# A change to a kernel

A Trainium2 kernel in Tile for eight cores. Each change is traced through the code before it is run; then its result is given, and at the end why.

## The inputs

From the reference program:

~~~python
kernel_name = 'mk_adaln_d1_jaxref_r4_08ee38'
~~~

The reference program's inputs, by name, type and shape, before any split over the cores:

~~~text
L0_attn_x: bfloat16 [4, 1024, 256]
L0_attn_wq: bfloat16 [256, 256]
L0_attn_bq: bfloat16 [256]
L0_attn_wk: bfloat16 [256, 256]
L0_attn_bk: bfloat16 [256]
L0_attn_wv: bfloat16 [256, 256]
L0_attn_bv: bfloat16 [256]
L0_attn_wg: bfloat16 [256, 256]
L0_attn_bg: bfloat16 [256]
L0_attn_wo: bfloat16 [256, 256]
L0_attn_bo: bfloat16 [256]
L0_attn_wd: bfloat16 [16, 256]
L0_attn_bd: bfloat16 [16]
L0_attn_gamma: bfloat16 [256]
L0_attn_beta: bfloat16 [256]
L0_ffn_norm_weight: bfloat16 [256]
L0_ffn_router_w: bfloat16 [8, 256]
L0_ffn_sw1: bfloat16 [256, 1024]
L0_ffn_sb1: bfloat16 [1024]
L0_ffn_sw2: bfloat16 [1024, 256]
L0_ffn_sb2: bfloat16 [256]
L0_ffn_ew1: bfloat16 [8, 256, 1024]
L0_ffn_eb1: bfloat16 [8, 1024]
L0_ffn_ew2: bfloat16 [8, 1024, 256]
L0_ffn_eb2: bfloat16 [8, 256]
L0_c: bfloat16 [4, 256]
L0_wmod: bfloat16 [256, 1536]
~~~

## The kernel

This version passes the check below.

~~~python
import math
from contextlib import ExitStack
import ml_dtypes
import numpy as np
import concourse.bass as bass
import concourse.tile as tile
from concourse import mybir
from concourse.replica_groups import get_cc_xor_peer_info
from concourse.kernels.custom_comms.mesh import tile_mesh_allgather_device
F32 = mybir.dt.float32
BF = mybir.dt.bfloat16
I32 = mybir.dt.int32
U32 = mybir.dt.uint32
ACTF = mybir.ActivationFunctionType
ALU = mybir.AluOpType
AX = mybir.AxisListType
GROUPS = [list(range(8))]
BATCH = ("core_a", "core_b")
L_MIN = 1e-30
L_MAX = 1e30
ALPHA = 0.95
def input_shard_spec():
    d = {"L0_c": (BATCH, None), "L0_attn_x": (BATCH, None, None)}
    for n in ("wq", "wk", "wv", "wg", "wd"):
        d["L0_attn_" + n] = ("hbm", None)
    for n in ("bq", "bk", "bv", "bg", "bd", "gamma", "beta"):
        d["L0_attn_" + n] = ("hbm",)
    return d
def _tables():
    p = np.arange(128)
    pad = np.zeros((128, 2, 2, 4, 32), np.float32)
    blk = np.zeros((128, 4), np.float32)
    for g in range(2):
        for j in range(4):
            for d in range(16):
                f = 16 * (4 * g + j)
                pad[f + d, g, 0, j, d] = 1.0
                if d % 2 == 0:
                    pad[f + d + 1, g, 1, j, d] = -1.0
                else:
                    pad[f + d - 1, g, 1, j, d] = 1.0
    kone = np.zeros((128, 1), np.float32)
    cos = np.zeros((4, 32, 1024))
    sin = np.zeros((4, 32, 1024))
    inv = 1.0 / 10000.0 ** (np.arange(0, 16, 2) / 16.0)
    ang = np.arange(1024)[None, :] * np.concatenate([inv, inv])[:, None]
    cos[:, 0:16] = np.cos(ang)
    sin[:, 0:16] = np.sin(ang)
    cos[:, 16:18] = 1.0
    losel = np.zeros((128, 1), np.float32)
    for j in range(4):
        blk[32 * j:32 * j + 16, j] = 1.0
        kone[32 * j + 16:32 * j + 18] = 1.0
    rope = np.concatenate([cos.reshape(128, 1024), sin.reshape(128, 1024)], 1).astype(ml_dtypes.bfloat16)
    small = np.concatenate([np.eye(128), np.ones((128, 128)), pad.reshape(128, -1), blk], 1).astype(ml_dtypes.bfloat16)
    dlt = (p[:, None] + 128 * np.arange(7)[None, :]).astype(np.float32)
    dpos4 = 4.0 * np.maximum(p[:, None] - p[None, :], 0)
    f32t = np.concatenate(
        [dlt, (128.0 - p)[:, None], kone, np.tile(np.arange(8.0), (128, 1)), dpos4, np.ones((128, 128)) / 16384.0], 1
    ).astype(np.float32)
    krow = (np.arange(1024)[None, :] - p[:, None]).astype(np.float32)
    return rope, small, f32t, krow
def kernel(tc, ins, outs):
    nc = tc.nc
    g_ = lambda n: ins["L0_" + n]
    out = outs[0]
    V, A, G, T = nc.vector, nc.scalar, nc.gpsimd, nc.tensor
    rope_np, small_np, f32_np, krow_np = _tables()
    rope_d = nc.inline_tensor(rope_np, name="tab_rope")
    small_d = nc.inline_tensor(small_np, name="tab_small")
    f32_d = nc.inline_tensor(f32_np, name="tab_f32")
    krow_d = nc.inline_tensor(krow_np, name="tab_krow")
    with (
        tc.tile_pool(name="const", bufs=1) as cp,
        tc.tile_pool(name="wts", bufs=1) as wp,
        tc.tile_pool(name="work", bufs=2) as sp,
        tc.tile_pool(name="psS", bufs=2, space=bass.MemoryType.PSUM) as psS,
        tc.tile_pool(name="psO", bufs=2, space=bass.MemoryType.PSUM) as psO,
        tc.tile_pool(name="psG", bufs=2, space=bass.MemoryType.PSUM) as psG,
        ExitStack() as stack,
    ):
        def gen(name, dtype=F32):
            return psG.tile([128, 512 if dtype == F32 else 1024], dtype, name=name, tag="gen")
        def big(name, dtype=F32):
            return psS.tile([128, 1024 if dtype == F32 else 2048], dtype, name=name, tag="S")
        pid = nc.sync.partition_id()
        par = pid & 1
        attn_scope = tc.tile_pool(name="attn", bufs=1)
        ap = attn_scope.__enter__()
        setup = tc.tile_pool(name="setup", bufs=1)
        up = setup.__enter__()
        xf = g_("attn_x")
        xt = up.tile([128, 8, 256], BF, name="xt")
        small = cp.tile([128, small_np.shape[1]], BF, name="small")
        f32t = cp.tile([128, f32_np.shape[1]], F32, name="f32t")
        ropet = ap.tile([128, 2, 1024], BF, name="ropet")
        wl = [up.tile([128, 256], BF, name=f"wl{i}") for i in range(4)]
        wmodA = up.tile([128, 2, 512], BF, name="wmodA")
        wmodB = up.tile([128, 2, 1024], BF, name="wmodB")
        cT = up.tile([128, 2], BF, name="cT")
        bqk = up.tile([128, 2], BF, name="bqk")
        wdl = up.tile([8, 256], BF, name="wdl")
        brow = ap.tile([128, 2, 128], BF, name="brow")
        bdr = up.tile([128, 8], BF, name="bdr")
        gbr = ap.tile([128, 2, 128], BF, name="gbr")
        def bcast(ap1d, n):
            return ap1d.unsqueeze(0).to_broadcast([n, ap1d.shape[0]])
        xflat = xf[:, :, :].rearrange("b t e -> (b t) e")
        for i in range(4):
            nc.sync.dma_start(out=xt[:, 2 * i:2 * i + 2, :], in_=xflat[256 * i:256 * i + 256, :].rearrange("(t p) e -> p t e", p=128))
        A.dma_start(out=small[:], in_=small_d[:, :])
        A.dma_start(out=wl[0][:], in_=g_("attn_wq")[:, :])
        A.dma_start(out=wl[1][:], in_=g_("attn_wk")[:, :])
        A.dma_start(out=cT[:], in_=g_("c")[:, :].rearrange("o (k p) -> p (o k)", p=128))
        A.dma_start(out=wmodA[:], in_=g_("wmod")[:, 0:512].rearrange("(k p) n -> p k n", p=128))
        for i, n in enumerate(("bq", "bk")):
            A.dma_start(out=bqk[:, i:i + 1], in_=g_("attn_" + n)[:].unsqueeze(1))
        nc.sync.dma_start(out=f32t[:], in_=f32_d[:, :])
        nc.sync.dma_start(out=ropet[:], in_=rope_d[:, :].rearrange("p (s t) -> p s t", s=2))
        nc.sync.dma_start(out=wl[2][:], in_=g_("attn_wv")[:, :])
        nc.sync.dma_start(out=wl[3][:], in_=g_("attn_wg")[:, :])
        nc.sync.dma_start(out=wdl[:], in_=g_("attn_wd")[:, :])
        nc.sync.dma_start(out=bdr[:], in_=bcast(g_("attn_bd")[:], 128))
        nc.sync.dma_start(out=brow[:, 0, :], in_=bcast(g_("attn_bv")[:], 128))
        nc.sync.dma_start(out=brow[:, 1, :], in_=bcast(g_("attn_bg")[:], 128))
        nc.sync.dma_start(out=wmodB[:], in_=g_("wmod")[:, 512:1536].rearrange("(k p) n -> p k n", p=128))
        nc.sync.dma_start(out=gbr[:, 0, :], in_=bcast(g_("attn_gamma")[:], 128))
        nc.sync.dma_start(out=gbr[:, 1, :], in_=bcast(g_("attn_beta")[:], 128))
        xo = cp.tile([128, 4, 256], BF, name="xo")
        nc.sync.dma_start(out=xo[:], in_=xflat[bass.ds(par * 512, 512), :].rearrange("(t p) e -> p t e", p=128))
        wol = cp.tile([128, 2, 2, 128], BF, name="wol")
        wo_v = g_("attn_wo")[:, :].rearrange("(t p) e -> p t e", p=128)
        for gg in range(2):
            off = par * 128 if gg == 0 else (1 - par) * 128
            nc.sync.dma_start(out=wol[:, :, gg, :], in_=wo_v[:, :, bass.ds(off, 128)])
        rwl = cp.tile([8, 256], BF, name="rwl")
        nc.sync.dma_start(out=rwl[:], in_=g_("ffn_router_w")[:, :])
        b1l = cp.tile([72, 128], BF, name="b1l")
        nc.sync.dma_start(out=b1l[0:64, :], in_=g_("ffn_eb1")[:, :].rearrange("e (j p) -> (e j) p", p=128))
        nc.sync.dma_start(out=b1l[64:72, :], in_=g_("ffn_sb1")[:].rearrange("(j p) -> j p", p=128))
        b2l = cp.tile([9, 256], BF, name="b2l")
        nc.sync.dma_start(out=b2l[0:8, :], in_=g_("ffn_eb2")[:, :])
        nc.sync.dma_start(out=b2l[8:9, :], in_=g_("ffn_sb2")[:].unsqueeze(0))
        nw = cp.tile([128, 256], BF, name="nw")
        nc.sync.dma_start(out=nw[:], in_=bcast(g_("ffn_norm_weight")[:], 128))
        bo = cp.tile([128, 256], BF, name="bo")
        nc.sync.dma_start(out=bo[:], in_=bcast(g_("attn_bo")[:], 128))
        w1 = wp.tile([128, 9, 2, 1024], BF, name="w1")
        w2 = wp.tile([128, 9, 8, 256], BF, name="w2")
        for e in [8] + list(range(8)):
            s1 = g_("ffn_sw1")[:, :] if e == 8 else g_("ffn_ew1")[e, :, :]
            s2 = g_("ffn_sw2")[:, :] if e == 8 else g_("ffn_ew2")[e, :, :]
            nc.sync.dma_start(out=w1[:, e, :, :], in_=s1.rearrange("(k p) n -> p k n", p=128))
            nc.sync.dma_start(out=w2[:, e, :, :], in_=s2.rearrange("(k p) n -> p k n", p=128))
        ident = small[:, 0:128]
        ones_bf = small[:, 128:256]
        pad = small[:, 256:768]
        blk = small[:, 768:772]
        dlt = f32t[:, 0:7]
        d128 = f32t[:, 7:8]
        kone = f32t[:, 8:9]
        iota8 = f32t[:, 9:17]
        dpos4 = f32t[:, 17:145]
        onesN = f32t[:, 145:273]
        A.preload_act_table_set("natural_log_exp_and_others")
        cst = cp.tile([128, 8], F32, name="cst")
        for j, v in enumerate((1e-5, 1e-8, -5.0 * math.log(2.0), 1e-30, 1.0)):
            V.memset(cst[:, j:j + 1], v)
        EPS5, EPS8, B5LN2, TINY, ONE = (cst[:, j:j + 1] for j in range(5))
        kTm = [[ap.tile([128, 1024], BF, name=f"kTm{g}{j}") for j in range(4)] for g in range(2)]
        qaug = [ap.tile([128, 8, 4, 32], BF, name=f"qaug{g}") for g in range(2)]
        v1 = ap.tile([128, 8, 8, 17], BF, name="v1")
        for j in range(4):
            V.memset(kTm[0][j][:], 0.0)
        V.memset(qaug[0][:], 0.0)
        G.memset(v1[:, :, :, 16:17], 1.0)
        for j in range(4):
            G.memset(kTm[1][j][:], 0.0)
        G.memset(qaug[1][:], 0.0)
        def rsqrt_act(dst, src, eps, n, scale=1.0, tag="rs"):
            t = sp.tile([128, n], F32, name=tag, tag=tag)
            A.activation(t[:], src, ACTF.Ln, bias=eps, scale=scale)
            A.activation(dst, t[:], ACTF.Exp, scale=-0.5)
        def sigmoid_act(dst, src, n, tag):
            t = sp.tile([128, n], F32, name=tag, tag=tag)
            V.tensor_scalar(t[:], src, -1.0, 40.0, ALU.mult, ALU.min)
            A.activation(t[:], t[:], ACTF.Exp)
            A.activation(t[:], t[:], ACTF.Ln, bias=ONE)
            A.activation(dst, t[:], ACTF.Exp, scale=-1.0)
        sg = up.tile([128, 2], F32, name="sg")
        sigmoid_act(sg[:], cT[:], 2, "sgc")
        scT = up.tile([128, 2], BF, name="scT")
        V.tensor_tensor(scT[:], cT[:], sg[:], ALU.mult)
        scB = up.tile([128, 2, 128], BF, name="scB")
        V.tensor_copy(scB[:], scT[:].unsqueeze(2).to_broadcast([128, 2, 128]))
        WT = [ap.tile([128, 2, 512], BF, name=f"WT{i}") for i in range(2)]
        def make_WT(i):
            for k in range(2):
                pw = gen("pw")
                T.matmul(pw[:], wl[i][:, 128 * k:128 * k + 128], pad, start=True, stop=True)
                A.activation(WT[i][:, k, :], pw[:], ACTF.Copy)
        make_WT(0)
        pm = gen("pm")
        for ch in range(4):
            for k in range(2):
                T.matmul(pm[:, ch:ch + 1], wmodA[:, k, 128 * ch:128 * ch + 128], scT[:, k:k + 1], start=(ch == 0 and k == 0), stop=(k == 1), skip_group_check=True)
        for i in range(4):
            T.matmul(pm[:, 8 + 2 * i:10 + 2 * i], pad[:, 128 * i:128 * i + 128], bqk[:], start=False, stop=True, skip_group_check=True)
        sac = cp.tile([128, 4], F32, name="sac")
        V.tensor_copy(sac[:, 0:2], pm[:, 0:2])
        V.tensor_scalar(sac[:, 2:4], pm[:, 2:4], 1.0, None, ALU.add)
        bcol = cp.tile([128, 4, 2], F32, name="bcol")
        V.tensor_copy(bcol[:].rearrange("p a b -> p (a b)"), pm[:, 8:16])
        for g in range(2):
            V.tensor_tensor(bcol[:, 2 * g, 1:2], bcol[:, 2 * g, 1:2], kone, ALU.add)
        pv = gen("pv", BF)
        for k in range(2):
            for i in range(2):
                T.transpose(pv[:, 256 * k + 128 * i:256 * k + 128 * i + 128], wl[2 + i][:, 128 * k:128 * k + 128], ident)
            T.transpose(pv[:, 512 + 8 * k:520 + 8 * k], wdl[:, 128 * k:128 * k + 128], ident[0:8, 0:8])
        WvgT = ap.tile([128, 2, 256], BF, name="WvgT")
        V.tensor_copy(WvgT[:].rearrange("p k n -> p (k n)"), pv[:, 0:512])
        wdT = up.tile([128, 2, 8], BF, name="wdT")
        V.tensor_copy(wdT[:].rearrange("p k n -> p (k n)"), pv[:, 512:528])
        xh = up.tile([128, 8, 256], BF, name="xh")
        stt = up.tile([128, 8, 6], F32, name="stt")
        mv = up.tile([128, 8, 2], F32, name="mv")
        rstd = up.tile([128, 8], F32, name="rstd")
        hT = ap.tile([128, 2, 1024], BF, name="hT")
        for hf in range(2):
            for t in range(4 * hf, 4 * hf + 4):
                V.bn_stats(stt[:, t, :], xt[:, t, :])
            for t in range(4 * hf, 4 * hf + 4):
                V.bn_aggr(mv[:, t, :], stt[:, t, :])
            rsqrt_act(rstd[:, 4 * hf:4 * hf + 4], mv[:, 4 * hf:4 * hf + 4, 1], EPS5, 4, tag="rs1")
        make_WT(1)
        for hf in range(2):
            for t in range(4 * hf, 4 * hf + 4):
                V.tensor_scalar(xh[:, t, :], xt[:, t, :], mv[:, t, 0:1], rstd[:, t:t + 1], ALU.subtract, ALU.mult)
            for k in range(2):
                px = gen("px", BF)
                for t in range(4):
                    T.transpose(px[:, 128 * t:128 * t + 128], xh[:, 4 * hf + t, 128 * k:128 * k + 128], ident)
                dst = hT[:, k, 512 * hf:512 * hf + 512]
                if k == 0:
                    A.activation(dst, px[:, 0:512], ACTF.Identity, scale=sac[:, 2 + k:3 + k], bias=sac[:, k:k + 1])
                else:
                    V.tensor_scalar(dst, px[:, 0:512], sac[:, 2 + k:3 + k], sac[:, k:k + 1], ALU.mult, ALU.add)
        QT = [ap.tile([128, 1024], BF, name=f"QT{g}") for g in range(2)]
        QTa = [ap.tile([128, 1024], BF, name=f"QTa{g}") for g in range(2)]
        nm = [ap.tile([128, 8, 4], F32, name=f"nm{g}") for g in range(2)]
        ksq = [ap.tile([128, 2], F32, name=f"ksq{g}") for g in range(2)]
        def proj_half(g, i, hf, fast):
            sl = slice(512 * hf, 512 * hf + 512)
            pp = big("pp") if fast else None
            pps = [pp[:, 0:512], pp[:, 512:1024]] if fast else [gen("pp0")[:], gen("pp1")[:]]
            for r in range(2):
                for k in range(2):
                    T.matmul(pps[r], WT[i][:, k, 256 * g + 128 * r:256 * g + 128 * r + 128], hT[:, k, sl], start=(k == 0), stop=(k == 1))
            t1 = sp.tile([128, 512], BF, name="t1", tag="t1")
            t2 = sp.tile([128, 512], BF, name="t2", tag="t2")
            if fast:
                t0 = sp.tile([128, 512], BF, name="t0", tag="t0")
                A.activation(t0[:], pps[0], ACTF.Identity, bias=bcol[:, 2 * g, i:i + 1])
                V.scalar_tensor_tensor(t2[:], pps[1], bcol[:, 2 * g + 1, i:i + 1], ropet[:, 1, sl], ALU.add, ALU.mult)
                (V if i == 0 else G).tensor_tensor(t1[:], t0[:], ropet[:, 0, sl], ALU.mult)
            else:
                V.scalar_tensor_tensor(t1[:], pps[0], bcol[:, 2 * g, i:i + 1], ropet[:, 0, sl], ALU.add, ALU.mult)
                V.scalar_tensor_tensor(t2[:], pps[1], bcol[:, 2 * g + 1, i:i + 1], ropet[:, 1, sl], ALU.add, ALU.mult)
            if i == 0:
                V.tensor_tensor(QT[g][:, sl], t1[:], t2[:], ALU.add)
            else:
                for j in range(4):
                    r = slice(32 * j, 32 * j + 32)
                    eng = G if fast and j > 0 else V
                    eng.tensor_tensor(kTm[g][j][r, sl], t1[r, :], t2[r, :], ALU.add)
                junk = sp.tile([128, 512], BF, name="junk", tag="junk", bufs=1)
                src = t0 if fast else t1
                if fast:
                    A.activation(junk[:], src[:], ACTF.Square, accum_out=ksq[g][:, hf:hf + 1])
                else:
                    V.scalar_tensor_tensor(junk[:], src[:], 1.0, src[:], ALU.mult, ALU.mult, accum_out=ksq[g][:, hf:hf + 1])
        pn2s = [None, None]
        def q_norm(g):
            q2 = sp.tile([128, 1024], BF, name="q2", tag="q2", bufs=1)
            V.tensor_tensor(q2[:], QT[g][:], QT[g][:], ALU.mult)
            kb = sp.tile([128, 128], BF, name="kb", tag="kb")
            ks1 = sp.tile([128, 1], F32, name="ks1", tag="ks1")
            V.tensor_tensor(ks1[:], ksq[g][:, 0:1], ksq[g][:, 1:2], ALU.add)
            V.tensor_copy(kb[:], ks1[:].to_broadcast([128, 128]))
            pn2 = gen("pn2")
            for t in range(8):
                T.matmul(pn2[:, 4 * t:4 * t + 4], q2[:, 128 * t:128 * t + 128], blk, start=(t == 0), stop=True, skip_group_check=True)
            T.matmul(pn2[:, 32:36], kb[:], blk, start=False, stop=True, skip_group_check=True)
            k2 = sp.tile([128, 4], F32, name="k2", tag="k2")
            V.tensor_copy(k2[:], pn2[:, 32:36])
            pr = sp.tile([128, 8, 4], F32, name="pr", tag="pr")
            V.tensor_tensor(pr[:], pn2[:, 0:32].rearrange("p (t j) -> p t j", j=4), k2[:].unsqueeze(1).to_broadcast([128, 8, 4]), ALU.mult)
            A.activation(pr[:], pr[:], ACTF.Ln, bias=TINY, scale=1.0 / 1024.0)
            A.activation(pr[:], pr[:], ACTF.Exp, scale=0.5)
            V.tensor_scalar(nm[g][:], pr[:], -ALPHA, None, ALU.mult)
        def q_shift(g):
            qa = qaug[g]
            V.tensor_copy(qa[:, :, :, 16], nm[g][:])
            V.tensor_tensor(qa[:, :, :, 17], nm[g][:], qa[:, :, :, 16], ALU.subtract)
            pq = gen("pq", BF)
            for t in range(8):
                T.transpose(pq[:, 128 * t:128 * t + 128], qa[:, t, :, :].rearrange("p j c -> p (j c)"), ident)
            V.tensor_tensor(QTa[g][:], QT[g][:], pq[:], ALU.add)
        for hf in range(2):
            proj_half(0, 0, hf, True)
        for hf in range(2):
            proj_half(0, 1, hf, True)
        def v_half(hf):
            pvv = gen("pvv")
            for t4 in range(4):
                for k in range(2):
                    T.matmul(pvv[:, 128 * t4:128 * t4 + 128], hT[:, k, 512 * hf + 128 * t4:512 * hf + 128 * t4 + 128], WvgT[:, k, 0:128], start=(k == 0), stop=(k == 1), skip_group_check=True)
            V.tensor_tensor(
                v1[:, 4 * hf:4 * hf + 4, :, 0:16],
                pvv[:].rearrange("p (t h c) -> p t h c", t=4, c=16),
                brow[:, 0, :].rearrange("p (h c) -> p h c", c=16).unsqueeze(1).to_broadcast([128, 4, 8, 16]),
                ALU.add,
            )
        q_norm(0)
        q_shift(0)
        phx = gen("phx")
        for k in range(2):
            for t in range(8):
                T.matmul(phx[:, k:k + 1], xh[:, t, 128 * k:128 * k + 128], ones_bf[:, 0:1], start=(t == 0 and k == 0), stop=(t == 7), skip_group_check=True)
        hm = up.tile([128, 2], F32, name="hm")
        V.scalar_tensor_tensor(hm[:], phx[:, 0:2], 1.0 / 1024.0, sac[:, 2:4], ALU.mult, ALU.mult)
        hmb = up.tile([128, 2, 128], BF, name="hmb")
        V.tensor_tensor(hm[:], hm[:], sac[:, 0:2], ALU.add)
        V.tensor_copy(hmb[:], hm[:].unsqueeze(2).to_broadcast([128, 2, 128]))
        pz = gen("pz")
        for k in range(2):
            T.matmul(pz[:, 0:8], hmb[:, k, :], wdT[:, k, :], start=(k == 0), stop=(k == 1))
        z = up.tile([128, 8], F32, name="z")
        V.tensor_tensor(z[:], pz[:, 0:8], bdr[:], ALU.add)
        pd = up.tile([128, 8], F32, name="pd")
        sigmoid_act(pd[:], z[:], 8, "sgz")
        A.activation(pd[:], pd[:], ACTF.Exp, scale=-8.0 * math.log(2.0), bias=B5LN2)
        ld = ap.tile([128, 8], F32, name="ld")
        A.activation(ld[:], pd[:], ACTF.Ln, scale=-1.0, bias=ONE)
        Dh = ap.tile([128, 8, 128], BF, name="Dh")
        for h in range(8):
            (V if h == 0 else G).tensor_scalar(Dh[:, h, :], dpos4, ld[:, h:h + 1], None, ALU.mult)
        facl = up.tile([128, 8, 8], F32, name="facl")
        V.tensor_tensor(facl[:, 0:7, :], ld[:].unsqueeze(1).to_broadcast([128, 7, 8]), dlt.unsqueeze(2).to_broadcast([128, 7, 8]), ALU.mult)
        V.tensor_scalar(facl[:, 7, :], ld[:], d128, None, ALU.mult)
        fac = ap.tile([128, 8, 8], F32, name="fac")
        A.activation(fac[:], facl[:], ACTF.Exp)
        Dq = fac[:, 7, :]
        for hf in range(2):
            v_half(hf)
        ld4 = ap.tile([128, 8], F32, name="ld4")
        V.tensor_scalar(ld4[:], ld[:], 4.0, None, ALU.mult)
        Vd = ap.tile([128, 28, 8, 17], BF, name="Vd")
        dbase = [0, 7, 13, 18, 22, 25, 27]
        def v_decay(g, d):
            n = 7 - d
            V.tensor_tensor(
                Vd[:, dbase[d]:dbase[d] + n, 4 * g:4 * g + 4, :],
                v1[:, d + 1:8, 4 * g:4 * g + 4, :],
                fac[:, d, 4 * g:4 * g + 4].unsqueeze(2).unsqueeze(1).to_broadcast([128, n, 4, 17]),
                ALU.mult,
            )
        for d in range(7):
            v_decay(0, d)
        bc = cp.tile([128, 1024], F32, name="bc")
        gabo = cp.tile([128, 256], F32, name="gabo")
        def mod_rows(ch):
            pr = gen("pmr")
            for k in range(2):
                T.matmul(pr[:], scB[:, k, :], wmodB[:, k, 512 * ch:512 * ch + 512], start=(k == 0), stop=(k == 1))
            V.tensor_copy(bc[:, 512 * ch:512 * ch + 512], pr[:])
        def mod_floor():
            G.tensor_scalar(bc[:, 512:768], bc[:, 512:768], 1.0, None, ALU.add)
            for c0 in (0, 768):
                sgn = sp.tile([128, 256], F32, name="sgn", tag="sgn", bufs=1)
                v = bc[:, c0:c0 + 256]
                G.tensor_scalar(sgn[:], v, 0.0, 2.0, ALU.is_ge, ALU.mult)
                G.tensor_scalar(sgn[:], sgn[:], -1.0, None, ALU.add)
                G.tensor_tensor(v, v, sgn[:], ALU.mult)
                G.tensor_scalar(v, v, 0.25, None, ALU.max)
                G.tensor_tensor(v, v, sgn[:], ALU.mult)
            G.tensor_tensor(gabo[:], bc[:, 0:256], bo[:], ALU.mult)
        mod_rows(0)
        mod_rows(1)
        setup.__exit__(None, None, None)
        ptp = stack.enter_context(tc.tile_pool(name="pt", bufs=4, reuse_waits="tile"))
        krow = ptp.tile([128, 1024], F32, name="krow", bufs=1)
        nc.sync.dma_start(out=krow[:], in_=krow_d[:, :])
        gt = ap.tile([128, 8, 128], BF, name="gt")
        gz = ap.tile([128, 8, 128], BF, name="gz")
        ge = ap.tile([128, 8, 128], F32, name="ge")
        def g_half(hf):
            pg = gen("pgt")
            for t4 in range(4):
                for k in range(2):
                    T.matmul(pg[:, 128 * t4:128 * t4 + 128], hT[:, k, 512 * hf + 128 * t4:512 * hf + 128 * t4 + 128], WvgT[:, k, 128:256], start=(k == 0), stop=(k == 1), skip_group_check=True)
            V.tensor_tensor(gz[:, 4 * hf:4 * hf + 4, :], pg[:].rearrange("p (t c) -> p t c", t=4), brow[:, 1, :].unsqueeze(1).to_broadcast([128, 4, 128]), ALU.add)
            e = ge[:, 4 * hf:4 * hf + 4, :]
            V.tensor_scalar(e, gz[:, 4 * hf:4 * hf + 4, :], -1.0, 40.0, ALU.mult, ALU.min)
        def g_exp():
            A.activation(ge[:], ge[:], ACTF.Exp)
        def g_add():
            V.tensor_scalar(ge[:], ge[:], 1.0, None, ALU.add)
        def g_rec(t):
            V.reciprocal(ge[:, t, :], ge[:, t, :])
        def g_mul():
            G.tensor_tensor(gt[:], gz[:], ge[:], ALU.mult)
        woT = cp.tile([128, 2, 256], BF, name="woT")
        rwT = cp.tile([128, 2, 8], BF, name="rwT")
        b1c = cp.tile([128, 72], F32, name="b1c")
        xb = cp.tile([128, 4, 256], F32, name="xb")
        def consts_a():
            pwo = gen("pwo", BF)
            for gg in range(2):
                for mo in range(2):
                    T.transpose(pwo[:, 256 * gg + 128 * mo:256 * gg + 128 * mo + 128], wol[:, mo, gg, :], ident)
                T.transpose(pwo[:, 512 + 8 * gg:520 + 8 * gg], rwl[:, 128 * gg:128 * gg + 128], ident[0:8, 0:8])
            for gg in range(2):
                V.tensor_tensor(woT[:, gg, :], pwo[:, 256 * gg:256 * gg + 256], bc[:, 0:256], ALU.mult)
            V.tensor_copy(rwT[:].rearrange("p k n -> p (k n)"), pwo[:, 512:528])
        def consts_b():
            pb1 = gen("pb1", BF)
            T.transpose(pb1[:, 0:72], b1l[:], ident[0:72, 0:72])
            V.tensor_copy(b1c[:], pb1[:, 0:72])
            for t in range(4):
                G.tensor_tensor(xb[:, t, :], xo[:, t, :], gabo[:], ALU.add)
        pay = ap.tile([128, 8, 128], BF, name="pay")
        rcv = cp.tile([128, 2, 4, 128], BF, name="rcv")
        lG = ap.tile([128, 8, 8], F32, name="lG")
        def scores(h, kt):
            g, j = h // 4, h % 4
            ps = big("ps")
            for hf in range(2):
                diag = kt // 4 == hf
                T.matmul(ps[:, 512 * hf:512 * hf + 512], kTm[g][j][:, 128 * kt:128 * kt + 128], QTa[g][:, 512 * hf:512 * hf + 512], start=True, stop=not diag, skip_group_check=True)
                if diag:
                    T.matmul(ps[:, 128 * kt:128 * kt + 128], ident, Dh[:, h, :], start=False, stop=True, skip_group_check=True)
            return ps
        def expo(ps):
            P = ptp.tile([128, 1024], BF, name="P", tag="P")
            A.activation(P[:], ps[:], ACTF.Exp, scale=0.25)
            return P
        def new_og(slow):
            return (psG if slow else psO).tile([128, 2, 8, 17], F32, name="og", tag="gen" if slow else "og")
        def weigh(h, kt, P, og):
            for qt in range(8):
                if qt >= kt:
                    rhs, f = v1[:, kt, h, :], 0
                else:
                    rhs, f = Vd[:, dbase[kt - qt - 1] + qt, h, :], 1
                T.matmul(og[:, f, qt, :], P[:, 128 * qt:128 * qt + 128], rhs, start=(kt == 0 and qt == 0), stop=(kt == 7), skip_group_check=True)
        def attn_slow(h):
            og = new_og(True)
            for kt in range(8):
                weigh(h, kt, expo(scores(h, kt)), og)
            return og
        def finish_head(h, og):
            g, j = h // 4, h % 4
            o = sp.tile([128, 8, 17], F32, name="o", tag="o")
            V.tensor_copy(o[:], og[:, 0, :, :])
            V.scalar_tensor_tensor(o[:, 0:7, :], og[:, 1, 0:7, :], Dq[:, h:h + 1], o[:, 0:7, :], ALU.mult, ALU.add)
            V.tensor_scalar(lG[:, h, :], o[:, :, 16], 1e-36, None, ALU.max)
            rl = sp.tile([128, 8], F32, name="rl", tag="rl")
            V.reciprocal(rl[:], lG[:, h, :])
            on = sp.tile([128, 8, 16], F32, name="on", tag="on")
            sq = sp.tile([128, 8, 16], F32, name="sq", tag="sq")
            s2 = sp.tile([128, 2], F32, name="s2", tag="s2")
            V.tensor_tensor(on[:], o[:, :, 0:16], rl[:].unsqueeze(2).to_broadcast([128, 8, 16]), ALU.mult)
            V.tensor_reduce(s2[:, 0:1], on[:], AX.XY, ALU.add)
            onf = on[:].rearrange("p t c -> p (t c)")
            V.scalar_tensor_tensor(sq[:].rearrange("p t c -> p (t c)"), onf, 1.0, onf, ALU.mult, ALU.mult, accum_out=s2[:, 1:2])
            pg = gen("pg")
            T.matmul(pg[:, 0:2], onesN, s2[:], start=True, stop=True)
            mg = sp.tile([128, 2], F32, name="mg", tag="mg")
            V.tensor_copy(mg[:], pg[:, 0:2])
            vr = sp.tile([128, 1], F32, name="vr", tag="vr")
            V.tensor_tensor(vr[:], mg[:, 0:1], mg[:, 0:1], ALU.mult)
            V.tensor_tensor(vr[:], mg[:, 1:2], vr[:], ALU.subtract)
            V.tensor_scalar(vr[:], vr[:], 0.0, None, ALU.max)
            yield
            rg = sp.tile([128, 1], F32, name="rg", tag="rg")
            rsqrt_act(rg[:], vr[:], EPS5, 1, tag="rs2")
            ag = sp.tile([128, 16], F32, name="ag", tag="ag")
            c0 = 16 * h
            V.tensor_scalar(ag[:], gbr[:, 0, c0:c0 + 16], rg[:, 0:1], None, ALU.mult)
            V.scalar_tensor_tensor(on[:], on[:], mg[:, 0:1], ag[:].unsqueeze(1).to_broadcast([128, 8, 16]), ALU.subtract, ALU.mult)
            V.tensor_tensor(on[:], on[:], gbr[:, 1, c0:c0 + 16].unsqueeze(1).to_broadcast([128, 8, 16]), ALU.add)
            V.tensor_tensor(pay[:, :, c0:c0 + 16], on[:], gt[:, :, c0:c0 + 16], ALU.mult)
        def true_max(h):
            g, j = h // 4, h % 4
            dmx = sp.tile([128, 8], F32, name="dmx", tag="dmx", bufs=1)
            for qt in range(8):
                ps = big("ps")
                for hf in range(2):
                    T.matmul(ps[:, 512 * hf:512 * hf + 512], QTa[g][:, 128 * qt:128 * qt + 128], kTm[g][j][:, 512 * hf:512 * hf + 512], start=True, stop=True)
                sc = sp.tile([128, 1024], F32, name="scs", tag="scs", bufs=1)
                V.tensor_scalar(sc[:], krow[:], -128.0 * qt, 0.0, ALU.add, ALU.max)
                V.scalar_tensor_tensor(sc[:], sc[:], ld4[:, h:h + 1], ps[:], ALU.mult, ALU.add)
                V.tensor_reduce(dmx[:, qt:qt + 1], sc[:], AX.X, ALU.max)
            V.tensor_tensor(nm[g][:, :, j], nm[g][:, :, j], dmx[:], ALU.subtract)
        def guard():
            lf = lG[:].rearrange("p j t -> p (j t)")
            ok = sp.tile([128, 64], F32, name="ok", tag="ok", bufs=1)
            okc = sp.tile([128, 1], F32, name="okc", tag="okc", bufs=1)
            V.tensor_scalar(ok[:], lf, L_MIN, None, ALU.is_ge)
            V.scalar_tensor_tensor(ok[:], lf, L_MAX, ok[:], ALU.is_le, ALU.mult, accum_out=okc[:])
            badb = sp.tile([128, 1], BF, name="badb", tag="badb", bufs=1)
            V.tensor_scalar(badb[:], okc[:], -1.0, 64.0, ALU.mult, ALU.add)
            pf = gen("pf")
            T.matmul(pf[0:1, 0:1], badb[:], ones_bf[:, 0:1], start=True, stop=True)
            fl = sp.tile([1, 1], I32, name="fl", tag="fl")
            V.tensor_copy(fl[:], pf[0:1, 0:1])
            return fl
        def redo(fl):
            fv = nc.values_load(fl[0:1, 0:1], min_val=0, max_val=8192)
            with tc.If(fv > 0):
                for h in range(8):
                    true_max(h)
                for g in range(2):
                    q_shift(g)
                for h in range(8):
                    for _ in finish_head(h, attn_slow(h)):
                        pass
        def exchange():
            with tc.collective(replica_groups=GROUPS, shared_outs=[rcv[:]], sems=1, alternate_barrier_sems=True) as cc:
                (recv,) = cc.sems
                for arm in tc.SwitchCoreId([mybir.EngineType.Pool], n=128):
                    p = arm.logical % 2
                    peer = get_cc_xor_peer_info(arm.logical, 1, node_id_4=arm.node_id_4)
                    cc.remote_dma(rcv[:, 1], pay[:, 4 - 4 * p:8 - 4 * p, :], remote_sem=recv, pid=peer.peer_pid, routing_id=peer.peer_routing_id, dma_engine_mask=peer.peer_dma_mask)
                    cc.remote_dma(rcv[:, 0], pay[:, 4 * p:4 * p + 4, :], remote_sem=recv, pid=arm.pa.pnc, routing_id=arm.pa.rid, dma_engine_mask=peer.peer_dma_mask)
                cc.wait_inc(recv, 32, acquire=[rcv[:]])
        bg = []
        bg += [lambda hf=hf: g_half(hf) for hf in range(2)]
        bg += [g_exp, g_add]
        bg += [lambda t=t: g_rec(t) for t in range(8)]
        bg += [g_mul]
        bg += [lambda hf=hf: proj_half(1, 1, hf, False) for hf in range(2)]
        bg += [lambda hf=hf: proj_half(1, 0, hf, False) for hf in range(2)]
        bg += [lambda: q_norm(1), lambda: q_shift(1)]
        bg += [lambda d=d: v_decay(1, d) for d in range(7)]
        bg += [mod_floor, consts_a, consts_b]
        its = [(h, kt) for h in range(8) for kt in range(8)]
        ps = scores(*its[0])
        og, fin = None, None
        for n, (h, kt) in enumerate(its):
            P = expo(ps)
            if n + 1 < len(its):
                ps = scores(*its[n + 1])
            if kt == 0:
                og = new_og(False)
            weigh(h, kt, P, og)
            if kt in (1, 4) and fin is not None:
                if next(fin, 1) == 1:
                    fin = None
            elif bg:
                bg.pop(0)()
                if h == 0:
                    bg.pop(0)()
            if kt == 7:
                fin = finish_head(h, og)
        next(fin)
        fl = guard()
        next(fin, None)
        redo(fl)
        exchange()
        stack.close()
        attn_scope.__exit__(None, None, None)
        fp = stack.enter_context(tc.tile_pool(name="ffn", bufs=2, reuse_waits="tile"))
        ffn_tiles = {}
        def post_tile(t):
            pt = gen("pt", BF)
            aT = fp.tile([128, 2, 128], BF, name="aT", tag="aT")
            for gg in range(2):
                T.transpose(pt[:, 128 * gg:128 * gg + 128], rcv[:, gg, t, :], ident)
            V.tensor_copy(aT[:].rearrange("p k n -> p (k n)"), pt[:, 0:256])
            po = gen("po")
            for gg in range(2):
                T.matmul(po[:, 0:256], aT[:, gg, :], woT[:, gg, :], start=(gg == 0), stop=(gg == 1))
            x2 = cp.tile([128, 256], F32, name=f"x2{t}")
            V.tensor_tensor(x2[:], po[:, 0:256], xb[:, t, :], ALU.add)
            s6 = sp.tile([128, 6], F32, name="s6", tag="s6")
            mv2 = sp.tile([128, 2], F32, name="mv2", tag="mv2")
            V.bn_stats(s6[:], x2[:])
            V.bn_aggr(mv2[:], s6[:])
            r2 = sp.tile([128, 1], F32, name="r2", tag="r2")
            rsqrt_act(r2[:], mv2[:, 1:2], EPS5, 1, tag="rs3")
            h2 = fp.tile([128, 256], F32, name="h2", tag="h2")
            V.scalar_tensor_tensor(h2[:], x2[:], mv2[:, 0:1], bc[:, 512:768], ALU.subtract, ALU.mult)
            V.scalar_tensor_tensor(h2[:], h2[:], r2[:, 0:1], bc[:, 256:512], ALU.mult, ALU.add)
            hs = fp.tile([128, 256], F32, name="hs", tag="hs")
            ss = sp.tile([128, 1], F32, name="ss", tag="ss")
            A.activation(hs[:], h2[:], ACTF.Square, accum_out=ss[:])
            r3 = sp.tile([128, 1], F32, name="r3", tag="r3")
            rsqrt_act(r3[:], ss[:], EPS8, 1, scale=1.0 / 256.0, tag="rs4")
            nb = fp.tile([128, 256], BF, name="nb", tag="nb")
            V.scalar_tensor_tensor(nb[:], h2[:], r3[:, 0:1], nw[:], ALU.mult, ALU.mult)
            return x2, nb
        nTs, combs, cbTs = [], [], []
        x2s = []
        def pre_half(hf):
            nT = cp.tile([128, 2, 256], BF, name=f"nT{hf}")
            pn = gen("pn", BF)
            for tt in range(2):
                x2, nb = post_tile(2 * hf + tt)
                x2s.append(x2)
                for k in range(2):
                    T.transpose(pn[:, 256 * k + 128 * tt:256 * k + 128 * tt + 128], nb[:, 128 * k:128 * k + 128], ident)
            V.tensor_copy(nT[:].rearrange("p k n -> p (k n)"), pn[:, 0:512])
            nTs.append(nT)
            return nT
        def route(hf):
            nT = nTs[hf]
            comb = cp.tile([128, 2, 9], F32, name=f"comb{hf}")
            cbT = cp.tile([9, 256], BF, name=f"cbT{hf}")
            pl = gen("pl")
            for tt in range(2):
                for k in range(2):
                    T.matmul(pl[:, 8 * tt:8 * tt + 8], nT[:, k, 128 * tt:128 * tt + 128], rwT[:, k, :], start=(tt == 0 and k == 0), stop=(k == 1), skip_group_check=True)
            pr = sp.tile([128, 16], F32, name="prb", tag="prb")
            sigmoid_act(pr[:], pl[:, 0:16], 16, "sgr")
            V.memset(comb[:, :, 8:9], 1.0)
            for tt in range(2):
                p8 = pr[:, 8 * tt:8 * tt + 8]
                v8 = sp.tile([128, 8], F32, name="v8", tag="v8")
                V.max(v8[:], p8)
                ix = sp.tile([128, 8], U32, name="ix", tag="ix")
                V.max_index(ix[:], v8[:], p8)
                ixf = sp.tile([128, 2], F32, name="ixf", tag="ixf")
                V.tensor_copy(ixf[:], ix[:, 0:2])
                den = sp.tile([128, 1], F32, name="den", tag="den")
                V.scalar_tensor_tensor(den[:], v8[:, 0:1], 1e-6, v8[:, 1:2], ALU.add, ALU.add)
                V.reciprocal(den[:], den[:])
                w12 = sp.tile([128, 2], F32, name="w12", tag="w12")
                V.tensor_scalar(w12[:], v8[:, 0:2], den[:, 0:1], None, ALU.mult)
                m1 = sp.tile([128, 8], F32, name="m1", tag="m1")
                V.tensor_scalar(m1[:], iota8, ixf[:, 0:1], w12[:, 0:1], ALU.is_equal, ALU.mult)
                V.tensor_scalar(comb[:, tt, 0:8], iota8, ixf[:, 1:2], w12[:, 1:2], ALU.is_equal, ALU.mult)
                V.tensor_tensor(comb[:, tt, 0:8], comb[:, tt, 0:8], m1[:], ALU.add)
            combb = sp.tile([128, 2, 9], BF, name="combb", tag="combb")
            V.tensor_copy(combb[:], comb[:])
            pct = gen("pct", BF)
            for tt in range(2):
                T.transpose(pct[0:9, 128 * tt:128 * tt + 128], combb[:, tt, :], ident)
            V.tensor_copy(cbT[:], pct[0:9, 0:256])
            combs.append(comb)
            cbTs.append(cbT)
        accs = {}
        def expert(hf, e):
            nT, comb = nTs[hf], combs[hf]
            hh = fp.tile([128, 8, 256], BF, name="hh", tag="hh", bufs=2)
            for q in range(2):
                ph = big("ph")
                for j4 in range(4):
                    jj = q * 4 + j4
                    for k in range(2):
                        T.matmul(ph[:, 256 * j4:256 * j4 + 256], w1[:, e, k, 128 * jj:128 * jj + 128], nT[:, k, :], start=(k == 0), stop=(k == 1), skip_group_check=True)
                for j4 in range(4):
                    jj = q * 4 + j4
                    src, dst, b = ph[:, 256 * j4:256 * j4 + 256], hh[:, jj, :], b1c[:, 8 * e + jj:8 * e + jj + 1]
                    if j4 < 2:
                        A.activation(dst, src, ACTF.Relu, bias=b)
                    else:
                        V.tensor_scalar(dst, src, b, 0.0, ALU.add, ALU.max)
            for tt in range(2):
                py = psO.tile([128, 256], F32, name="py", tag="og")
                for jj in range(8):
                    T.matmul(py[:], hh[:, jj, 128 * tt:128 * tt + 128], w2[:, e, jj, :], start=(jj == 0), stop=(jj == 7 and e != 8))
                if e == 8:
                    T.matmul(py[:], cbTs[hf][:, 128 * tt:128 * tt + 128], b2l[:], start=False, stop=True)
                    acc = fp.tile([128, 256], F32, name="acc", tag="acc", bufs=4)
                    accs[hf, tt] = acc
                    V.tensor_copy(acc[:], py[:])
                else:
                    acc = accs[hf, tt]
                    V.scalar_tensor_tensor(acc[:], py[:], comb[:, tt, e:e + 1], acc[:], ALU.mult, ALU.add)
        out_v = out[:, :, :].rearrange("b n f -> (b n) f").rearrange("(r h t p) f -> h p r t f", r=8, h=2, p=128)
        def finish_half(hf):
            ob = fp.tile([128, 2, 256], BF, name="ob", tag="ob")
            for tt in range(2):
                acc = accs[hf, tt]
                V.tensor_tensor(acc[:], acc[:], bc[:, 768:1024], ALU.mult)
                V.tensor_tensor(ob[:, tt, :], acc[:], x2s[2 * hf + tt][:], ALU.add)
            ev = fp.tile([128, 8, 2, 256], BF, name=f"ev", tag="ev", bufs=2)
            tile_mesh_allgather_device(tc, ev[:].rearrange("p r t f -> p r (t f)"), ob[:].rearrange("p t f -> p (t f)"), "R p f -> S p R f", replica_groups=GROUPS)
            for r in range(8):
                nc.sync.dma_start(out=out_v[hf, :, r], in_=ev[:, r])
        pre_half(0)
        route(0)
        expert(0, 8)
        pre_half(1)
        for e in range(8):
            expert(0, e)
            if e == 0:
                route(1)
        finish_half(0)
        for e in [8] + list(range(8)):
            expert(1, e)
        finish_half(1)
~~~

## The check

Each version is built for the chip and then run in the instruction-level simulator with its race detector on. The run must end, and the outputs must be finite and agree with the reference within bounds. A version can fail by a data race, a semaphore race, a deadlock, NaN or inf, wrong values, a read of memory that it has not written, or a refusal by the build. The simulator fills memory that was never written with NaN and refuses most reads of bytes that still belong to an earlier tile. Tile gives a tile its slot at its first write; tiles of one tag take their slots in the order in which the code first writes them, while other ready work may be reordered; a deadlock over slots is found when the kernel is built. The race detector takes semaphore waits and drains, with what follows from them, as order. Queue order serves between TensorE's matmuls and transposes, except in the row-tile case below; on another engine it does not order a compute instruction's write after an earlier compute instruction's read, whatever the distance. It also counts as data races, when nothing orders them, two engines on one PSUM bank and 32-partition quadrant, reads included; two matmuls from different row tiles of one tiling mode into one bank and quadrant; and two Pool instructions in which different Q7 cores both read or both write the same 16 partitions, the cores being counted from each operand's start partition. A wait on an engine's compute instruction covers its earlier compute instructions. Most reads of SBUF or PSUM bytes last written under another tensor's name are refused, padding included.

## Change 1, to the kernel above

~~~diff
--- before.py
+++ after.py
@@ -106,15 +106,16 @@
         def bcast(ap1d, n):
             return ap1d.unsqueeze(0).to_broadcast([n, ap1d.shape[0]])
         xflat = xf[:, :, :].rearrange("b t e -> (b t) e")
+        A.preload_act_table_set("natural_log_exp_and_others")
         for i in range(4):
             nc.sync.dma_start(out=xt[:, 2 * i:2 * i + 2, :], in_=xflat[256 * i:256 * i + 256, :].rearrange("(t p) e -> p t e", p=128))
+        A.dma_start(out=cT[:], in_=g_("c")[:, :].rearrange("o (k p) -> p (o k)", p=128))
+        A.dma_start(out=wl[0][:], in_=g_("attn_wq")[:, :])
         A.dma_start(out=small[:], in_=small_d[:, :])
-        A.dma_start(out=wl[0][:], in_=g_("attn_wq")[:, :])
         A.dma_start(out=wl[1][:], in_=g_("attn_wk")[:, :])
-        A.dma_start(out=cT[:], in_=g_("c")[:, :].rearrange("o (k p) -> p (o k)", p=128))
-        A.dma_start(out=wmodA[:], in_=g_("wmod")[:, 0:512].rearrange("(k p) n -> p k n", p=128))
+        nc.sync.dma_start(out=wmodA[:], in_=g_("wmod")[:, 0:512].rearrange("(k p) n -> p k n", p=128))
         for i, n in enumerate(("bq", "bk")):
-            A.dma_start(out=bqk[:, i:i + 1], in_=g_("attn_" + n)[:].unsqueeze(1))
+            nc.sync.dma_start(out=bqk[:, i:i + 1], in_=g_("attn_" + n)[:].unsqueeze(1))
         nc.sync.dma_start(out=f32t[:], in_=f32_d[:, :])
         nc.sync.dma_start(out=ropet[:], in_=rope_d[:, :].rearrange("p (s t) -> p s t", s=2))
         nc.sync.dma_start(out=wl[2][:], in_=g_("attn_wv")[:, :])
@@ -162,7 +163,6 @@
         iota8 = f32t[:, 9:17]
         dpos4 = f32t[:, 17:145]
         onesN = f32t[:, 145:273]
-        A.preload_act_table_set("natural_log_exp_and_others")
         cst = cp.tile([128, 8], F32, name="cst")
         for j, v in enumerate((1e-5, 1e-8, -5.0 * math.log(2.0), 1e-30, 1.0)):
             V.memset(cst[:, j:j + 1], v)
@@ -187,19 +187,35 @@
             A.activation(t[:], t[:], ACTF.Exp)
             A.activation(t[:], t[:], ACTF.Ln, bias=ONE)
             A.activation(dst, t[:], ACTF.Exp, scale=-1.0)
-        sg = up.tile([128, 2], F32, name="sg")
-        sigmoid_act(sg[:], cT[:], 2, "sgc")
-        scT = up.tile([128, 2], BF, name="scT")
-        V.tensor_tensor(scT[:], cT[:], sg[:], ALU.mult)
-        scB = up.tile([128, 2, 128], BF, name="scB")
-        V.tensor_copy(scB[:], scT[:].unsqueeze(2).to_broadcast([128, 2, 128]))
         WT = [ap.tile([128, 2, 512], BF, name=f"WT{i}") for i in range(2)]
         def make_WT(i):
             for k in range(2):
                 pw = gen("pw")
                 T.matmul(pw[:], wl[i][:, 128 * k:128 * k + 128], pad, start=True, stop=True)
                 A.activation(WT[i][:, k, :], pw[:], ACTF.Copy)
+        xh = up.tile([128, 8, 256], BF, name="xh")
+        stt = up.tile([128, 8, 6], F32, name="stt")
+        mv = up.tile([128, 8, 2], F32, name="mv")
+        rstd = up.tile([128, 8], F32, name="rstd")
+        hT = ap.tile([128, 2, 1024], BF, name="hT")
+        sg = up.tile([128, 2], F32, name="sg")
+        sigmoid_act(sg[:], cT[:], 2, "sgc")
+        def stats(hf):
+            for t in range(4 * hf, 4 * hf + 4):
+                V.bn_stats(stt[:, t, :], xt[:, t, :])
+            for t in range(4 * hf, 4 * hf + 4):
+                V.bn_aggr(mv[:, t, :], stt[:, t, :])
+        def stats_r(hf):
+            rsqrt_act(rstd[:, 4 * hf:4 * hf + 4], mv[:, 4 * hf:4 * hf + 4, 1], EPS5, 4, tag="rs1")
+        stats(0)
+        stats_r(0)
+        scT = up.tile([128, 2], BF, name="scT")
+        V.tensor_tensor(scT[:], cT[:], sg[:], ALU.mult)
+        scB = up.tile([128, 2, 128], BF, name="scB")
+        V.tensor_copy(scB[:], scT[:].unsqueeze(2).to_broadcast([128, 2, 128]))
         make_WT(0)
+        stats(1)
+        stats_r(1)
         pm = gen("pm")
         for ch in range(4):
             for k in range(2):
@@ -222,17 +238,6 @@
         V.tensor_copy(WvgT[:].rearrange("p k n -> p (k n)"), pv[:, 0:512])
         wdT = up.tile([128, 2, 8], BF, name="wdT")
         V.tensor_copy(wdT[:].rearrange("p k n -> p (k n)"), pv[:, 512:528])
-        xh = up.tile([128, 8, 256], BF, name="xh")
-        stt = up.tile([128, 8, 6], F32, name="stt")
-        mv = up.tile([128, 8, 2], F32, name="mv")
-        rstd = up.tile([128, 8], F32, name="rstd")
-        hT = ap.tile([128, 2, 1024], BF, name="hT")
-        for hf in range(2):
-            for t in range(4 * hf, 4 * hf + 4):
-                V.bn_stats(stt[:, t, :], xt[:, t, :])
-            for t in range(4 * hf, 4 * hf + 4):
-                V.bn_aggr(mv[:, t, :], stt[:, t, :])
-            rsqrt_act(rstd[:, 4 * hf:4 * hf + 4], mv[:, 4 * hf:4 * hf + 4, 1], EPS5, 4, tag="rs1")
         make_WT(1)
         for hf in range(2):
             for t in range(4 * hf, 4 * hf + 4):
@@ -263,7 +268,7 @@
                 t0 = sp.tile([128, 512], BF, name="t0", tag="t0")
                 A.activation(t0[:], pps[0], ACTF.Identity, bias=bcol[:, 2 * g, i:i + 1])
                 V.scalar_tensor_tensor(t2[:], pps[1], bcol[:, 2 * g + 1, i:i + 1], ropet[:, 1, sl], ALU.add, ALU.mult)
-                (V if i == 0 else G).tensor_tensor(t1[:], t0[:], ropet[:, 0, sl], ALU.mult)
+                V.tensor_tensor(t1[:], t0[:], ropet[:, 0, sl], ALU.mult)
             else:
                 V.scalar_tensor_tensor(t1[:], pps[0], bcol[:, 2 * g, i:i + 1], ropet[:, 0, sl], ALU.add, ALU.mult)
                 V.scalar_tensor_tensor(t2[:], pps[1], bcol[:, 2 * g + 1, i:i + 1], ropet[:, 1, sl], ALU.add, ALU.mult)
@@ -272,7 +277,7 @@
             else:
                 for j in range(4):
                     r = slice(32 * j, 32 * j + 32)
-                    eng = G if fast and j > 0 else V
+                    eng = G if j > 0 else V
                     eng.tensor_tensor(kTm[g][j][r, sl], t1[r, :], t2[r, :], ALU.add)
                 junk = sp.tile([128, 512], BF, name="junk", tag="junk", bufs=1)
                 src = t0 if fast else t1
@@ -307,10 +312,32 @@
             for t in range(8):
                 T.transpose(pq[:, 128 * t:128 * t + 128], qa[:, t, :, :].rearrange("p j c -> p (j c)"), ident)
             V.tensor_tensor(QTa[g][:], QT[g][:], pq[:], ALU.add)
+        phx = gen("phx")
+        for k in range(2):
+            for t in range(8):
+                T.matmul(phx[:, k:k + 1], xh[:, t, 128 * k:128 * k + 128], ones_bf[:, 0:1], start=(t == 0 and k == 0), stop=(t == 7), skip_group_check=True)
+        hm = up.tile([128, 2], F32, name="hm")
+        V.scalar_tensor_tensor(hm[:], phx[:, 0:2], 1.0 / 1024.0, sac[:, 2:4], ALU.mult, ALU.mult)
+        hmb = up.tile([128, 2, 128], BF, name="hmb")
+        V.tensor_tensor(hm[:], hm[:], sac[:, 0:2], ALU.add)
+        V.tensor_copy(hmb[:], hm[:].unsqueeze(2).to_broadcast([128, 2, 128]))
         for hf in range(2):
             proj_half(0, 0, hf, True)
+        pz = gen("pz")
+        for k in range(2):
+            T.matmul(pz[:, 0:8], hmb[:, k, :], wdT[:, k, :], start=(k == 0), stop=(k == 1))
+        z = up.tile([128, 8], F32, name="z")
+        V.tensor_tensor(z[:], pz[:, 0:8], bdr[:], ALU.add)
+        pd = up.tile([128, 8], F32, name="pd")
+        sigmoid_act(pd[:], z[:], 8, "sgz")
+        A.activation(pd[:], pd[:], ACTF.Exp, scale=-8.0 * math.log(2.0), bias=B5LN2)
+        ld = ap.tile([128, 8], F32, name="ld")
+        A.activation(ld[:], pd[:], ACTF.Ln, scale=-1.0, bias=ONE)
         for hf in range(2):
             proj_half(0, 1, hf, True)
+        Dh = ap.tile([128, 8, 128], BF, name="Dh")
+        for h in range(8):
+            (V if h == 0 else G).tensor_scalar(Dh[:, h, :], dpos4, ld[:, h:h + 1], None, ALU.mult)
         def v_half(hf):
             pvv = gen("pvv")
             for t4 in range(4):
@@ -324,28 +351,6 @@
             )
         q_norm(0)
         q_shift(0)
-        phx = gen("phx")
-        for k in range(2):
-            for t in range(8):
-                T.matmul(phx[:, k:k + 1], xh[:, t, 128 * k:128 * k + 128], ones_bf[:, 0:1], start=(t == 0 and k == 0), stop=(t == 7), skip_group_check=True)
-        hm = up.tile([128, 2], F32, name="hm")
-        V.scalar_tensor_tensor(hm[:], phx[:, 0:2], 1.0 / 1024.0, sac[:, 2:4], ALU.mult, ALU.mult)
-        hmb = up.tile([128, 2, 128], BF, name="hmb")
-        V.tensor_tensor(hm[:], hm[:], sac[:, 0:2], ALU.add)
-        V.tensor_copy(hmb[:], hm[:].unsqueeze(2).to_broadcast([128, 2, 128]))
-        pz = gen("pz")
-        for k in range(2):
-            T.matmul(pz[:, 0:8], hmb[:, k, :], wdT[:, k, :], start=(k == 0), stop=(k == 1))
-        z = up.tile([128, 8], F32, name="z")
-        V.tensor_tensor(z[:], pz[:, 0:8], bdr[:], ALU.add)
-        pd = up.tile([128, 8], F32, name="pd")
-        sigmoid_act(pd[:], z[:], 8, "sgz")
-        A.activation(pd[:], pd[:], ACTF.Exp, scale=-8.0 * math.log(2.0), bias=B5LN2)
-        ld = ap.tile([128, 8], F32, name="ld")
-        A.activation(ld[:], pd[:], ACTF.Ln, scale=-1.0, bias=ONE)
-        Dh = ap.tile([128, 8, 128], BF, name="Dh")
-        for h in range(8):
-            (V if h == 0 else G).tensor_scalar(Dh[:, h, :], dpos4, ld[:, h:h + 1], None, ALU.mult)
         facl = up.tile([128, 8, 8], F32, name="facl")
         V.tensor_tensor(facl[:, 0:7, :], ld[:].unsqueeze(1).to_broadcast([128, 7, 8]), dlt.unsqueeze(2).to_broadcast([128, 7, 8]), ALU.mult)
         V.tensor_scalar(facl[:, 7, :], ld[:], d128, None, ALU.mult)
@@ -460,7 +465,7 @@
             for kt in range(8):
                 weigh(h, kt, expo(scores(h, kt)), og)
             return og
-        def finish_head(h, og):
+        def finish_head(h, og, slow=False):
             g, j = h // 4, h % 4
             o = sp.tile([128, 8, 17], F32, name="o", tag="o")
             V.tensor_copy(o[:], og[:, 0, :, :])
@@ -491,7 +496,10 @@
             V.tensor_scalar(ag[:], gbr[:, 0, c0:c0 + 16], rg[:, 0:1], None, ALU.mult)
             V.scalar_tensor_tensor(on[:], on[:], mg[:, 0:1], ag[:].unsqueeze(1).to_broadcast([128, 8, 16]), ALU.subtract, ALU.mult)
             V.tensor_tensor(on[:], on[:], gbr[:, 1, c0:c0 + 16].unsqueeze(1).to_broadcast([128, 8, 16]), ALU.add)
-            V.tensor_tensor(pay[:, :, c0:c0 + 16], on[:], gt[:, :, c0:c0 + 16], ALU.mult)
+            if h < 5 and not slow:
+                V.tensor_copy(pay[:, :, c0:c0 + 16], on[:])
+            else:
+                V.tensor_tensor(pay[:, :, c0:c0 + 16], on[:], gt[:, :, c0:c0 + 16], ALU.mult)
         def true_max(h):
             g, j = h // 4, h % 4
             dmx = sp.tile([128, 8], F32, name="dmx", tag="dmx", bufs=1)
@@ -525,7 +533,7 @@
                 for g in range(2):
                     q_shift(g)
                 for h in range(8):
-                    for _ in finish_head(h, attn_slow(h)):
+                    for _ in finish_head(h, attn_slow(h), True):
                         pass
         def exchange():
             with tc.collective(replica_groups=GROUPS, shared_outs=[rcv[:]], sems=1, alternate_barrier_sems=True) as cc:
@@ -536,16 +544,16 @@
                     cc.remote_dma(rcv[:, 1], pay[:, 4 - 4 * p:8 - 4 * p, :], remote_sem=recv, pid=peer.peer_pid, routing_id=peer.peer_routing_id, dma_engine_mask=peer.peer_dma_mask)
                     cc.remote_dma(rcv[:, 0], pay[:, 4 * p:4 * p + 4, :], remote_sem=recv, pid=arm.pa.pnc, routing_id=arm.pa.rid, dma_engine_mask=peer.peer_dma_mask)
                 cc.wait_inc(recv, 32, acquire=[rcv[:]])
-        bg = []
-        bg += [lambda hf=hf: g_half(hf) for hf in range(2)]
-        bg += [g_exp, g_add]
-        bg += [lambda t=t: g_rec(t) for t in range(8)]
-        bg += [g_mul]
-        bg += [lambda hf=hf: proj_half(1, 1, hf, False) for hf in range(2)]
-        bg += [lambda hf=hf: proj_half(1, 0, hf, False) for hf in range(2)]
-        bg += [lambda: q_norm(1), lambda: q_shift(1)]
-        bg += [lambda d=d: v_decay(1, d) for d in range(7)]
-        bg += [mod_floor, consts_a, consts_b]
+        def gate_early():
+            G.tensor_tensor(pay[:, :, 0:80], pay[:, :, 0:80], gt[:, :, 0:80], ALU.mult)
+        vd = [lambda d=d: v_decay(1, d) for d in range(7)]
+        pj = lambda i, hf: (lambda: proj_half(1, i, hf, False))
+        idle = lambda: None
+        bg = [idle, mod_floor, pj(1, 0), idle, vd[0], pj(1, 1), idle, vd[1], idle, pj(0, 0), vd[2], vd[3], idle, pj(0, 1), vd[4], vd[5], lambda: q_norm(1), vd[6], lambda: q_shift(1)]
+        bg += [lambda: g_half(0), idle, lambda: g_half(1), g_exp, g_add]
+        for t in range(8):
+            bg += [lambda t=t: g_rec(t)]
+        bg += [consts_a, g_mul, consts_b]
         its = [(h, kt) for h in range(8) for kt in range(8)]
         ps = scores(*its[0])
         og, fin = None, None
@@ -561,8 +569,8 @@
                     fin = None
             elif bg:
                 bg.pop(0)()
-                if h == 0:
-                    bg.pop(0)()
+            if (h, kt) == (6, 0):
+                gate_early()
             if kt == 7:
                 fin = finish_head(h, og)
         next(fin)
~~~

### Trace

1. The diff, hunk by hunk.
 - `preload_act_table_set` moves ahead of the DMAs. `cT` and `wl[0]` load first on A; `wmodA` and `bqk` load from sync.
 - `xh, stt, mv, rstd, hT, sg` are declared earlier, and `stats`/`stats_r` run around `make_WT(0)`, before `pm`. The old statistics loop goes.
 - `proj_half`: the fast `t1` multiply is always on V. In both modes the `kTm[g][j]` adds with `j > 0` go to G, which is new for g = 1.
 - `phx`/`hm`/`hmb` move before `proj_half(0, 0, ...)`, `pz` to `ld` between the q and k projections, and `Dh` before `q_norm(0)`. All PSUM here is tag `gen`, 2 slots.
 - `finish_head` gains `slow`. Heads 0 to 4 copy `on` to `pay` ungated; `redo` passes True.
 - `gate_early` on G multiplies `pay[:, :, 0:80]` by `gt`. `bg` is rebuilt and popped once per trip; the gate is at (6, 0).

2. Early hunks: is every name written before its read? `sigmoid_act(sg[:], cT[:], 2, "sgc")` uses `ONE`, and `stats_r` uses `EPS5`. Both are slices of `cst`, whose memsets stay above them. `stats(0)` reads `xt[:, 0:4]`, loaded by the first two sync DMAs. `scT` reads `sg` after the call. No tile is added to `cp`, `ap` or `up`, so there is no space growth.

3. `gen` slots in the setup. `make_WT(0)` uses two tiles, each emptied by its `A.activation`. Then come `pm`, `pv`, two more `pw`, four `px`, `phx` and `pz`. `pm` is last read by the `bcol` copy, `phx` by the first `hm` instruction, and `pz` by `z`. The fast projections between `phx` and `pz` use `big`, tag `S`, so no `gen` tile waits for one that comes later. No cycle forms.

4. Does `phx` at its new place read complete data? It reads `xh[:, t, ...]` for t = 0..7, all written in the loop over `hf` just above. `hm` needs `sac`, filled from `pm` earlier. The matmul with `start=(t == 0 and k == 0)` clears the bank's bits; column 1's first matmul finds its bit clear and overwrites, which is the PSUM page's rule in the Trainium skill. `pz` reads `wdT`, copied from `pv` earlier, and `z` reads `bdr`, loaded by DMA. `Dh` reads `ld`, now earlier, and `facl` still follows. Values are unchanged.

5. Fast `t1` on V: `t0` comes from A, `ropet` from DMA, both in SBUF at partition 0, so no quadrant mismatch arises. It also removes a full-width Pool write of `t1` ahead of partition-offset Pool reads.

6. New Pool adds for g = 1: `eng.tensor_tensor(kTm[g][j][r, sl], t1[r, :], t2[r, :], ALU.add)`, r = 32:64, 64:96, 96:128. All operands are SBUF, which is legal for Pool. Question: `G.memset(kTm[1][j][:], 0.0)` starts at partition 0, so partitions 32–47 belong to its core 2, while the add's output starting at 32 counts them as core 0. Both write the same bytes on Pool, and the GPSIMD page of the Trainium skill says consecutive Pool instructions are no barrier between cores. Is there a wait between?

7. Follow tag `t1`, 2 slots: (0,0,hf0) slot 0, (0,0,hf1) slot 1, (0,1,hf0) slot 0, (0,1,hf1) slot 1, then `pj(1, 0)` slot 0. V's first write of that tile must wait for the readers of (0,1,hf0), among them the G adds into `kTm[0][1..3]`. Those come on the Pool queue after the g = 1 memsets, which have no inputs and stand far earlier in the code. A wait on an engine's compute instruction covers its earlier compute instructions, so V's write follows the memsets. The G adds of `pj(1, 0)` then wait for V's `t1`/`t2`. The chain G add, V write, G add is made of semaphore waits, and `pj(1, 1)` comes later still. The double write is ordered.

8. Other Pool overlaps of this kind: the `t1` and `t2` slots are read by Pool only in slices starting at 32, 64 and 96, with the same core counts each time, and are written by V. The two halves write disjoint columns of `kTm[1][j]`. The V read of `t1` for `junk` is beside G reads, with which it does not conflict. TensorE's reads of `kTm[1]` depend on the V and G writes both.

9. `bg` by hand. Its length is 19 + 5 + 8 + 3 = 35. Head 0 has `fin` None, so it pops 8 items, 0 to 7. For later heads kt = 1 runs to the yield (returning None, not 1), kt = 4 ends the generator, leaving 6 pops. Thus h = 1 takes 8–13, h = 2 14–19, h = 3 20–25, h = 4 26–31 and h = 5 32–34, at kt 0, 2, 3. All 35 run.

10. Are head 4's inputs ready? `pj` items are at 2, 5, 9, 13; `q_norm(1)` at 16, `q_shift(1)` at 18 (h = 2, kt = 6), and the last `v_decay` at 17. `scores(4, 0)` is written at (3, 7). Everything precedes it. `ksq[1]` has both columns by item 5.

11. Gate inputs. `g_half(0)` is 19, `g_half(1)` 21, `g_exp` 23 and `g_add`... The first list ends at index 18, so the second is 19 to 23: `g_half(0)`, idle, `g_half(1)`, `g_exp` at 22, `g_add` at 23. `g_rec` takes 24–31, `consts_a` 32, `g_mul` 33 (h = 5, kt = 2), `consts_b` 34. `mod_floor` at 1 precedes `consts_a` and `consts_b`, which read `bc` and `gabo`; its own `bc` input comes from `mod_rows` before the loop.

12. Is each head gated exactly once? Head h's second half runs at (h + 1, 4). Head 4 finishes at (5, 4) with a copy, so columns 0 to 79 = 5 × 16 are all written before (6, 0). Head 5 finishes at (6, 4) and multiplies by `gt` itself, as do 6 and 7. The gate covers precisely 0 to 4. `gt` is complete from item 33, and `pay` in and out are the same AP, so each core reads only its own partitions. RAW from V and the exchange's read are tracked dependencies. The extra bf16 rounding of `on` in `pay` is about one part in 256 at most, small beside the other bf16 steps.

13. `redo`: `finish_head(h, attn_slow(h), True)` multiplies for all heads and overwrites `pay` after the gate, so no double or missing gate if taken. The `fin` of head 7 is completed before it.

14. `gen` in the loop: the slow projection holds two tiles, both emptied by V instructions of the same call; `finish_head`'s `pg` is emptied by `mg` before its yield. No tile stays held across pops.

15. Weighing: no fault remained. The riskiest new access is the G add into `kTm[1][j]` over the Pool memset by other cores, a write after write on one tile, which Tile tracks and orders. The forecast is a pass.

Verdict before the run: it passes the check (chance of passing: 85 in 100).

### Result

The version passed the check.

## Why change 1 passed

A near version read memory that it had not written, or went out of bounds:

~~~text
concourse.bass_interp.WorkerFailure: Worker process crashed during simulation: 1 (exit code 1), 2 (exit code 1), 3 (exit code 1), 4 (exit code 1), 5 (exit code 1), 6 (exit code 1), 7 (exit code 1), 8 (exit code 1)
Worker 1 raised RuntimeError: Attempt to read data for sbuf tensor gt_535 (id: 101) accessed memory that's uninitialized
(The other workers' errors are in this exception's `raised`, and on stderr.)
~~~

From that version to this one:

~~~diff
--- before.py
+++ after.py
@@ -497,5 +497,5 @@
             V.scalar_tensor_tensor(on[:], on[:], mg[:, 0:1], ag[:].unsqueeze(1).to_broadcast([128, 8, 16]), ALU.subtract, ALU.mult)
             V.tensor_tensor(on[:], on[:], gbr[:, 1, c0:c0 + 16].unsqueeze(1).to_broadcast([128, 8, 16]), ALU.add)
-            if h < 4 and not slow:
+            if h < 5 and not slow:
                 V.tensor_copy(pay[:, :, c0:c0 + 16], on[:])
             else:
@@ -546,5 +546,5 @@
                 cc.wait_inc(recv, 32, acquire=[rcv[:]])
         def gate_early():
-            G.tensor_tensor(pay[:, :, 0:64], pay[:, :, 0:64], gt[:, :, 0:64], ALU.mult)
+            G.tensor_tensor(pay[:, :, 0:80], pay[:, :, 0:80], gt[:, :, 0:80], ALU.mult)
         vd = [lambda d=d: v_decay(1, d) for d in range(7)]
         pj = lambda i, hf: (lambda: proj_half(1, i, hf, False))
@@ -570,5 +570,5 @@
             elif bg:
                 bg.pop(0)()
-            if (h, kt) == (5, 0):
+            if (h, kt) == (6, 0):
                 gate_early()
             if kt == 7:
~~~

The easiest place to break is `gate_early`, which reads `gt`. The only writer of `gt` is `g_mul`, at index 33 of the 35 entries in `bg` (19 + 5 + 8 + 3).

Head 0 pops 8 entries. Each later head has 6 popping trips while entries last, because `kt in (1, 4)` goes to `fin`. Heads 1 to 4 therefore end at index 31. Head 5 pops `consts_a` at kt 0, `g_mul` at kt 2 and `consts_b` at kt 3. The gate at `(h, kt) == (6, 0)` follows `g_mul`.

The near version gated at `(5, 0)`, just after `consts_a` and one pop before `g_mul`. No earlier write of `gt` stood in the code for the read to depend on. Its run stopped with "sbuf tensor gt_535 ... accessed memory that's uninitialized". The deciding rule, that unwritten memory may as a rule not be read, comes from the check and the message.

The move also shifts which heads are gated late. Head 4 finishes at (5, 4), before the gate, so `h < 5` and `0:80` (5 × 16 columns) cover heads 0 to 4 exactly. Heads 5 to 7 multiply by `gt` in `finish_head`, from (6, 4) on. Both Pool multiplies start at partition 0, so each core reads its own output.

On a chip. No chip run of this version is shown, and a pass in the simulator leaves that open.

The trace in hindsight. The forecast was right. Steps 9, 11 and 12 decided it: the pop count puts `g_mul` at (5, 2), before the gate at (6, 0), with columns 0 to 79 complete by (5, 4). The near version's run bears out one part of that timing: no write of `gt` stands before a gate at (5, 0).

Step 1 lists `sg` among the tiles declared earlier; the diff moves it later, to after `hT`. Nothing turns on it.

Step 11 first says "`g_exp` 23"; the true index is 22, as its next sentence corrects.

Step 15 calls the Pool add over the memset "the riskiest new access"; the near version failed at the gate's read of `gt`, which steps 11 and 12 had closed. Step 7's ordering of the memsets ahead of the earlier Pool adds assumes the scheduler kept code order. The pass settles that double write for the simulator only. Whether the `redo` branch was taken is not shown.

To carry over. When a consumer is placed at a fixed trip of a loop that drains a background list, count the pops per trip and check that the producer's entry comes out earlier. When the consumer moves, recount which loop items it must now cover.
